# A change to a kernel

A Trainium2 kernel in Tile for eight cores. Each change is traced through the code before it is run; then its result is given, and at the end why.

## The inputs

From the reference program:

~~~python
kernel_name = 'mk_vit_tower_d1_tok_img256_4c2545'
~~~

The reference program's inputs, by name, type and shape, before any split over the cores:

~~~text
x: bfloat16 [16, 3, 512, 512]
L0_tok_W: bfloat16 [256, 768]
L0_tok_b: bfloat16 [256]
L0_attn_w_qkv: bfloat16 [256, 768]
L0_attn_w_out: bfloat16 [256, 256]
L0_attn_b_out: bfloat16 [256]
L0_attn_kan_a: bfloat16 [256]
L0_attn_kan_b: bfloat16 [256]
L0_ffn_sW1: bfloat16 [256, 256]
L0_ffn_sb1: bfloat16 [256]
L0_ffn_sW2: bfloat16 [256, 128]
L0_ffn_sb2: bfloat16 [128]
L0_ffn_sW3: bfloat16 [128, 256]
L0_ffn_sb3: bfloat16 [256]
L0_ffn_eW1: bfloat16 [4, 256, 128]
L0_ffn_eb1: bfloat16 [4, 128]
L0_ffn_eW2: bfloat16 [4, 128, 64]
L0_ffn_eb2: bfloat16 [4, 64]
L0_ffn_eW3: bfloat16 [4, 64, 256]
L0_ffn_eb3: bfloat16 [4, 256]
L0_ffn_gW: bfloat16 [256, 4]
L0_ffn_gb: bfloat16 [4]
~~~

## The kernel

This version passes the check below. Parts that the changes do not touch are left out, as marked.

~~~python
import itertools
from collections import deque
import numpy as np
import ml_dtypes
import concourse.tile as tile
from concourse import bass, mybir
from concourse.kernels.custom_comms.mesh import tile_mesh_allgather_device
F32 = mybir.dt.float32
BF16 = mybir.dt.bfloat16
F16 = mybir.dt.float16
I16 = mybir.dt.int16
I32 = mybir.dt.int32
ACTF = mybir.ActivationFunctionType
ALU = mybir.AluOpType
AX = mybir.AxisListType
PSUM = bass.MemoryType.PSUM
NTOK = 1024
CW = 512
CSC = 65536.0 / (4.0 * np.pi)
WSC = 16.0
MR = 1.5 * 2.0**23 * 2048.0
SINSC = float(2.0 * np.pi / 65536.0 * (1.0 - 1e-6))
PSC = 32.0 ** -0.5
EPS = 1e-5
def input_shard_spec():
    return {"x": (("core_a", "core_b", "hbm"), None, None, None)}
def _consts():
# ... lines 28 to 69 left out
    tri = np.tile((np.arange(4)[None, :] < np.arange(4)[:, None]).astype(np.float32).reshape(1, 16), (128, 4))
    mask = np.concatenate([mask.reshape(128, 32), isl, tri], axis=1)
    blk = np.zeros((128, 128), np.float32)
# ... lines 73 to 80 left out
class K:
    def __init__(self, tc, ins, out, dev):
        self.tc, self.nc, self.ins, self.out, self.dev = tc, tc.nc, ins, out, dev
        self.lag = deque()
    def pa(self):
        return self.psa.tile([128, 1024], F32, name="pa")
    def pd(self):
        return self.psd.tile([128, 512], F32, name="pd")
    def mm(self, out, lhsT, rhs, start, stop):
        for ct in range(lhsT.shape[-1] // 32):
            c = slice(32 * ct, 32 * ct + 32)
            self.nc.tensor.matmul(out[c], lhsT=lhsT[:, c], rhs=rhs, start=start, stop=stop,
                                  tile_position=(0, 32 * ct), skip_group_check=True)
    def pump(self, n=1):
        for _ in range(n):
            if self.lag:
                self.lag.popleft()()
    def setup(self):
        nc, ins, C = self.nc, self.ins, self.const
        cs = _consts()
        shapes = dict(ident=BF16, mag=F16, ru=F16, rv=F16, rr=BF16, mask=F32, rep=BF16, sel=BF16, blk=BF16)
        self.t = t = {n: C.tile(list(cs[n].shape), d, name="c_" + n) for n, d in shapes.items()}
        def table(n, eng):
            eng.dma_start(out=t[n][:], in_=nc.inline_tensor(cs[n], name="tab_" + n)[:, :])
        wn, wq = [v[:].rearrange("p a b -> p (a b)")[:, 0:1536].rearrange("p (t k) -> p t k", t=2) for v in self.vt]
        tokb = C.tile([128, 2], BF16, name="tokb")
        ab = C.tile([16, 2, 8, 2], BF16, name="ab")
        self.ones256 = C.tile([128, 128], BF16, name="ones256")
# ... lines 109 to 129 left out
        for _ in range(9):
            nc.tensor.matmul(pw[:], lhsT=self.ones256[:], rhs=warm, start=True, stop=True)
        self.wt = C.tile([96, 8, 2, 128], BF16, name="wt")
        idn = self.id3[:, 0, 0:128]
        wn2 = self.kT[1][:].rearrange("p a b -> p (a b)")[:, 0:1536].rearrange("p (t x i r) -> p t x i r", t=2, x=8, i=2)
        for et, cp in ((0, nc.vector.tensor_copy), (1, nc.scalar.copy)):
            cp(wn2[:, et, :, :, :], wn[:, et, :].rearrange("p (r x i) -> p x i r", x=8, i=2))
        for q in range(2):
            ps = self.pd()
            pb = ps[0:96, :].bitcast(BF16).rearrange("p (x t f) -> p x t f", x=4, t=2)
            for x in range(4):
                for et in range(2):
                    src = wn2[:, et, 4 * q + x, :, :].rearrange("p i r -> p (i r)")
                    nc.tensor.transpose(pb[:, x, et, :], src, idn)
            nc.vector.tensor_copy(self.wt[:, 4 * q:4 * q + 2, :, :], pb[:, 0:2, :, :])
            nc.scalar.copy(self.wt[:, 4 * q + 2:4 * q + 4, :, :], pb[:, 2:4, :, :])
        for _ in range(8):
            nc.tensor.matmul(pw[:], lhsT=self.ones256[:], rhs=warm, start=True, stop=True)
        self.tokb = C.tile([128, 2], F32, name="f_tokb")
        nc.vector.tensor_copy(self.tokb[:], tokb[:])
        self.epst = C.tile([128, 1], F32, name="epst")
        nc.vector.memset(self.epst[:], EPS)
        self.lncs = C.tile([128, 1], F32, name="lncs")
        nc.vector.memset(self.lncs[:], float(np.log(CSC / WSC)))
        self.row4096 = C.tile([128, 512], F16, name="row4096")
        nc.vector.memset(self.row4096[:], 4096.0)
        o = self.ones128 = C.tile([128, 128], BF16, name="ones128")
        nc.vector.memset(o[:], 1.0)
        self.ones32, self.onesr, self.onesr16 = o[:, 0:32], o[0:1, :], o[0:16, :]
        self.wq = C.tile([128, 2, 256], F16, name="wq")
        self.wkd = C.tile([128, 2, 4, 2, 2, 32], F16, name="wkd")
        self.wk = C.tile([128, 2, 256], F16, name="wk")
        self.wv = C.tile([128, 2, 256], F16, name="wv")
        self.wks = C.tile([128, 2, 2, 4, 3, 4, 8], F16, name="wks")
        nc.vector.memset(self.wks[:], 0.0)
        self.wq_in = wq
        self.ab = ab
    def scale_k(self):
        nc, wq = self.nc, self.wq_in
        for et in range(2):
            for tt in range(2):
                src = wq[:, et, 256 + 128 * tt:256 + 128 * tt + 128].rearrange("p (j s r) -> p j s r", j=4, s=4)
                for x in range(2):
                    nc.vector.tensor_scalar_mul(self.wks[:, et, tt, :, x, :, :].rearrange("p s j r -> p j s r"), src, WSC)
    def scale_rest(self):
        nc, wq = self.nc, self.wq_in
        for et in range(2):
            for m in range(2):
                nc.vector.tensor_scalar_mul(
                    self.wkd[:, et, :, :, m, :].rearrange("p h j d -> p (h j) d"),
                    wq[:, et, 256:512].rearrange("p (h d) -> p h d", d=32), WSC)
        for et in range(2):
            for tt in range(2):
                src = wq[:, et, 256 + 128 * tt:256 + 128 * tt + 128].rearrange("p (j s r) -> p j s r", j=4, s=4)
                nc.vector.tensor_scalar_mul(
                    self.wk[:, et, 128 * tt:128 * tt + 128].rearrange("p (s j r) -> p j s r", s=4, j=4), src, -WSC)
            nc.vector.tensor_scalar_mul(self.wv[:, et, :], wq[:, et, 512:768], WSC)
            nc.vector.tensor_scalar_mul(self.wq[:, et, :], wq[:, et, 0:256], WSC)
    def setup2(self):
        nc, ins, C = self.nc, self.ins, self.const
        todo = []
        def vec(name, pat, shape):
            b = C.tile(shape, BF16, name="b_" + name)
            nc.gpsimd.dma_start(out=b[:], in_=pat)
            f = C.tile(shape, F32, name="f_" + name)
            todo.append((f, b))
            return f
        def wload(name, pat, shape):
            b = C.tile(shape, BF16, name="w_" + name)
            nc.gpsimd.dma_start(out=b[:], in_=pat)
            return b
        nc.gpsimd.dma_start(out=self.t["blk"][:], in_=nc.inline_tensor(_consts()["blk"], name="tab_blk")[:, :])
        nc.gpsimd.dma_start(out=self.t["sel"][:], in_=nc.inline_tensor(_consts()["sel"], name="tab_sel")[:, :])
        self.wo = wload("wo", ins["L0_attn_w_out"][:, :].rearrange("(t p) k -> p t k", p=128), [128, 2, 256])
        with nc.allow_non_contiguous_dma("small bias vectors"):
            self.bout = vec("bout", ins["L0_attn_b_out"][:].rearrange("(t p) -> p t", p=128), [128, 2])
            self.sb1 = vec("sb1", ins["L0_ffn_sb1"][:].rearrange("(t p) -> p t", p=128), [128, 2])
            self.sb2 = vec("sb2", ins["L0_ffn_sb2"][:].rearrange("(t p) -> p t", p=128), [128, 1])
            self.eb1 = vec("eb1", ins["L0_ffn_eb1"][:, :].rearrange("e p -> p e"), [128, 4])
            self.eb2 = vec("eb2", ins["L0_ffn_eb2"][:, :].rearrange("(r e) f -> (e f) r", e=2), [128, 2])
        self.sw1 = wload("sw1", ins["L0_ffn_sW1"][:, :].rearrange("(t p) k -> p t k", p=128), [128, 2, 256])
        self.sw2 = wload("sw2", ins["L0_ffn_sW2"][:, :].rearrange("(t p) k -> p t k", p=128), [128, 2, 128])
        self.sw3 = wload("sw3", ins["L0_ffn_sW3"][:, :], [128, 256])
        self.ew1 = C.tile([128, 4, 2, 128], BF16, name="ew1")
        self.ew2 = C.tile([128, 4, 64], BF16, name="ew2")
        self.ew3 = C.tile([128, 2, 256], BF16, name="ew3")
        for e in range(4):
            nc.gpsimd.dma_start(out=self.ew1[:, e, :, :], in_=ins["L0_ffn_eW1"][e, :, :].rearrange("(t p) k -> p t k", p=128))
            nc.gpsimd.dma_start(out=self.ew2[:, e, :], in_=ins["L0_ffn_eW2"][e, :, :])
            nc.gpsimd.dma_start(out=self.ew3[64 * (e % 2):64 * (e % 2) + 64, e // 2, :], in_=ins["L0_ffn_eW3"][e, :, :])
        self.gw = wload("gw", ins["L0_ffn_gW"][:, :].rearrange("(t p) k -> p t k", p=128), [128, 2, 4])
        self.gb = wload("gb", ins["L0_ffn_gb"][:].rearrange("(o k) -> o k", o=1), [1, 4])
        self.b3 = C.tile([5, 256], BF16, name="b3")
        nc.gpsimd.dma_start(out=self.b3[0:4, :], in_=ins["L0_ffn_eb3"][:, :])
        nc.gpsimd.dma_start(out=self.b3[4:5, :], in_=ins["L0_ffn_sb3"][:].rearrange("(o k) -> o k", o=1))
        for f, b in todo:
            nc.gpsimd.tensor_copy(f[:], b[:])
    def kan_weights(self):
        nc, ab, C, W = self.nc, self.ab, self.const, self.const
        if True:
            aa = W.tile([16, 2, 16], F32, name="aa")
            abf = ab[:].rearrange("p n q r -> p (n q r)")
            nc.vector.scalar_tensor_tensor(aa[:].rearrange("p n w -> p (n w)"), abf, -1.0, abf, ALU.mult, ALU.max)
            mn = W.tile([16, 16], F32, name="mn")
            nc.vector.tensor_tensor(mn[:], aa[:, 0, :], aa[:, 1, :], ALU.min)
            nc.vector.tensor_tensor(aa[:, 0, :], aa[:, 0, :], aa[:, 1, :], ALU.max)
            nc.vector.scalar_tensor_tensor(mn[:], mn[:], 0.41422, aa[:, 0, :], ALU.mult, ALU.add)
            nc.vector.tensor_reduce(aa[:, 1, 0:1], mn[:], AX.X, ALU.add)
            kb = W.tile([16, 1], BF16, name="kb")
            nc.vector.tensor_scalar_mul(kb[:], aa[:, 1, 0:1], 1.03 * PSC)
            fr = W.tile([16, 2, 2, 8], F32, name="fr")
            nc.vector.tensor_tensor(fr[:, 0, :, :], ab[:, :, :, 1], ab[:, :, :, 0], ALU.add)
            nc.vector.tensor_tensor(fr[:, 1, :, :], ab[:, :, :, 1], ab[:, :, :, 0], ALU.subtract)
            fq = W.tile([16, 2, 2, 2, 4], F32, name="fq")
            for b in range(4):
                hi, lo = fr[:, :, :, 4 + b], fr[:, :, :, 3 - b]
                nc.vector.tensor_tensor(fq[:, :, 0, :, b], hi, lo, ALU.add)
                nc.vector.tensor_tensor(fq[:, :, 1, :, b], hi, lo, ALU.subtract)
            gc = W.tile([16, 2, 2, 2, 4], BF16, name="gc")
            for tA in range(2):
                for tC in range(2):
                    for tB in range(2):
                        n = tA + tB + tC
                        x = 1 if n % 2 == 0 else 0
                        nc.vector.tensor_scalar_mul(gc[:, tA, tC, tB, :], fq[:, tC, tB, x, :], 1.0 if n < 2 else -1.0)
            yield
            ps = self.pd()
            nc.tensor.matmul(ps[:, 0:1], lhsT=self.onesr16[:], rhs=kb[:], start=True, stop=True)
            self.kb = C.tile([128, 1], F32, name="kbound")
            nc.vector.tensor_copy(self.kb[:], ps[:, 0:1])
            ps = self.pd()
            for tA in range(2):
                nc.tensor.matmul(ps[:, 0:16], lhsT=self.t["rep"][:, 128 * tA:128 * tA + 128],
                                 rhs=gc[:, tA, :, :, :].rearrange("p c b q -> p (c b q)"),
                                 start=(tA == 0), stop=(tA == 1))
            self.wT = C.tile([128, 2, 32], BF16, name="wT")
            mk = self.t["mask"][:, 0:32].rearrange("p (g v) -> p g v", g=4)
            for m in range(2):
                src = ps[:, 8 * m:8 * m + 8].rearrange("p (o v) -> p o v", o=1).to_broadcast([128, 4, 8])
                nc.vector.tensor_tensor(self.wT[:, m, :].rearrange("p (g v) -> p g v", g=4), mk, src, ALU.mult)
    def load_x(self, b, c, engs):
        xt = self.big.tile([128, 16, 512], BF16, name="big")
        x = self.ins["x"]
        n = 0
        for ch in range(3):
            src = x[b, ch, 256 * c:256 * c + 256, :].rearrange("(n y) w -> y n w", y=16)
            for r, w in ((16 * ch, 0), (48 + 16 * ch, 1)):
                engs[n % len(engs)].dma_start(out=xt[r:r + 16, :, 0:512 - w], in_=src[:, :, w:])
                n += 1
        self.xt[b, c] = xt
    def embed(self, b, c, hb=None):
        nc = self.nc
        xt = self.xt[b, c]
        sl = slice(CW * c, CW * c + CW)
        for et in range(2):
            ps = self.pd()
            for i in range(8):
                self.mm(ps[:].rearrange("p (n w) -> p n w", n=16), self.wt[:, i, et, :],
                        xt[0:96, :, :].rearrange("p n (w x) -> p n w x", x=16)[:, :, :, 2 * i], i == 0, i == 7)
                yield
            if hb is not None:
                nc.scalar.activation(hb[:, et, :], ps[:], ACTF.Identity, bias=self.tokb[:, et:et + 1])
            nc.vector.tensor_scalar_add(self.h[b][:, et, sl], ps[:], self.tokb[:, et:et + 1])
        yield
    def ln(self, h, hb, n, bias, fast, have=False):
        nc, wk = self.nc, self.work
        if not have:
            if fast:
                nc.scalar.copy(hb, h)
                yield
            else:
                nc.gpsimd.tensor_copy(hb, h)
                yield
                yield
            yield
        pm = self.pd()
        for et in range(2):
            self.mm(pm[:, 0:n], self.ones256[:], hb[:, et, :], et == 0, et == 1)
        hc = wk.tile([128, 2, CW], F32, name="hc")
        sq = wk.tile([128, 2, CW], BF16, name="sq")
        for et in range(2):
            nc.vector.tensor_tensor(hc[:, et, 0:n], h[:, et, :], pm[:, 0:n], ALU.subtract)
            if fast:
                nc.scalar.activation(sq[:, et, 0:n], hc[:, et, 0:n], ACTF.Square)
            else:
                nc.vector.tensor_tensor(sq[:, et, 0:n], hc[:, et, 0:n], hc[:, et, 0:n], ALU.mult)
        for _ in range(4):
            yield
        pv = self.pd()
        for et in range(2):
            self.mm(pv[:, 0:n], self.ones256[:], sq[:, et, 0:n], et == 0, et == 1)
        yield
        lv = wk.tile([128, CW], F32, name="lv")
        nc.scalar.activation(lv[:, 0:n], pv[:, 0:n], ACTF.Ln, bias=self.epst[:])
        rs = lv
        if bias is None:
            nc.scalar.activation(rs[:, 0:n], lv[:, 0:n], ACTF.Exp, scale=-0.5)
        else:
            nc.scalar.activation(rs[:, 0:n], lv[:, 0:n], ACTF.Exp, scale=-0.5, bias=bias[:])
        yield
        self.lnout = hc, rs
    def ln1(self, b, c, fast, hb=None):
        nc, wk = self.nc, self.work
        sl = slice(CW * c, CW * c + CW)
        have = hb is not None
        if not have:
            hb = wk.tile([128, 2, CW], BF16, name="hb", bufs=2)
        yield from self.ln(self.h[b][:, :, sl], hb[:], CW, self.lncs, fast, have)
        hc, rs = self.lnout
        xn = wk.tile([128, 2, CW], F16, name="xn", bufs=2)
        for et in range(2):
            nc.vector.tensor_tensor(xn[:, et, :], hc[:, et, :], rs[:], ALU.mult)
        self.xn[b, c] = xn
        yield
    def kproj_direct(self, b, c):
        nc, wk = self.nc, self.work
        sl = slice(CW * c, CW * c + CW)
        xn = self.xn[b, c]
        ck = self.t["mag"][:, 256:352]
        for t in range(2):
            for s in range(4):
                ps = self.pd()
                for et in range(2):
                    self.mm(ps[0:96, :], self.wks[:, et, t, s, :, :, :].rearrange("p x j r -> p (x j r)"), xn[:, et, :], et == 0, False)
                    yield
                self.mm(ps[0:96, :], ck, self.row4096[:], False, True)
                y = ps[0:96, :].bitcast(I16).rearrange("p (n s) -> p n s", s=2)[:, :, 0]
                hi = wk.tile([128, CW], F16, name="hi", bufs=2)
                nc.vector.tensor_scalar(hi[0:96, :], y, MR, MR, ALU.add, ALU.subtract)
                nc.vector.scalar_tensor_tensor(self.ys[t][0:96, s, sl], y, self.isl[0:96, 0:1], hi[0:96, :], ALU.mult, ALU.subtract)
                yield
    def kproj(self, b, c, fast):
        nc, wk = self.nc, self.work
        sl = slice(CW * c, CW * c + CW)
        xn = self.xn[b, c]
        engs = [nc.sync, nc.gpsimd] if fast else [nc.sync]
        n = 0
        for t in range(2):
            ps = self.pd()
            for et in range(2):
                self.mm(ps[:], self.wk[:, et, 128 * t:128 * t + 128], xn[:, et, :], et == 0, False)
                yield
            self.mm(ps[:], self.t["mag"][:, 0:128], self.row4096[:], False, True)
            y = ps[:].bitcast(I16).rearrange("p (n s) -> p n s", s=2)[:, :, 0]
            hi = wk.tile([128, CW], F16, name="hi", bufs=2)
            lo = wk.tile([128, CW], F16, name="lo", bufs=2)
            nc.vector.tensor_scalar(hi[:], y, MR, MR, ALU.add, ALU.subtract)
            nc.vector.tensor_tensor(lo[:], hi[:], y, ALU.subtract)
            ys = self.ys[t]
            for s in range(4):
                for x, q in ((0, hi), (1, lo)):
                    engs[n % len(engs)].dma_start(out=ys[32 * x:32 * x + 32, s, sl], in_=q[32 * s:32 * s + 32, :])
                    n += 1
            yield
    def qv(self, b, c, fast):
        nc = self.nc
        sl = slice(CW * c, CW * c + CW)
        xn = self.xn[b, c]
        for t in range(2):
            ps = self.pd()
            for et in range(2):
                self.mm(ps[:], self.wq[:, et, 128 * t:128 * t + 128], xn[:, et, :], et == 0, et == 1)
                yield
            qc = self.work.tile([128, CW], BF16, name="qc", bufs=4)
            nc.vector.tensor_scalar_mul(qc[:], ps[:], 1.0 / CSC)
            qa = self.work.tile([128, CW], BF16, name="qa")
            nc.vector.tensor_scalar(qa[:].bitcast(I16), qc[:].bitcast(I16), 0x7FFF, None, ALU.bitwise_and)
            for j in range(4):
                for m in range(2):
                    r = 64 * (j % 2) + 32 * m
                    nc.sync.dma_start(out=self.qz[b][r:r + 32, 4 * t + j, sl], in_=qc[32 * j:32 * j + 32, :])
            yield
            ps = self.pd()
            self.mm(ps[:], self.t["blk"][:], qa[:], True, True)
            nc.vector.tensor_reduce(self.fl[b][:, 2 * c + t:2 * c + t + 1], ps[:], AX.X, ALU.max)
            yield
        for p2 in range(2):
            ps = self.pd()
            for i in range(2):
                kt = 2 * p2 + i
                for et in range(2):
                    self.mm(ps[:, 256 * i:256 * i + 256], xn[:, et, 128 * kt:128 * kt + 128], self.wv[:, et, :], i == 0 and et == 0, et == 1)
                yield
            nc.vector.tensor_scalar_mul(self.vt[b][:, 4 * c + 2 * p2:4 * c + 2 * p2 + 2, :], ps[:].rearrange("p (i f) -> p i f", i=2), 1.0 / CSC)
            yield
    def mc(self, b, c):
        nc = self.nc
        sl = slice(CW * c, CW * c + CW)
        xn = self.xn[b, c]
        for hp2 in range(2):
            pc = self.pa()
            for i in range(2):
                hp = 2 * hp2 + i
                o = pc[:, CW * i:CW * i + CW]
                for et in range(2):
                    self.mm(o, self.wkd[:, et, hp, :, :, :].rearrange("p j m d -> p (j m d)"), xn[:, et, :], et == 0, False)
                self.mm(o, self.t["mag"][:, 128:256], self.row4096[:], False, True)
            y = pc[:].bitcast(I16).rearrange("p (h n s) -> p h n s", h=2, s=2)[:, :, :, 0]
            nc.scalar.activation(self.kT[b][:, 2 * hp2:2 * hp2 + 2, sl], y, ACTF.Sin, scale=SINSC)
            self.pump()
            yield
    def sin_tile(self, pp, name, bufs):
        o = self.uvp.tile([128, 2, CW], BF16, name=name, bufs=bufs)
        y = pp[:].bitcast(I16).rearrange("p (h n s) -> p h n s", h=2, s=2)[:, :, :, 0]
        self.nc.scalar.activation(o[:], y, ACTF.Sin, scale=SINSC)
        return o
    def kan(self, b):
        nc = self.nc
        ru = self.t["ru"][:].rearrange("p (j k f) -> p j k f", j=4, k=2)
        rv = self.t["rv"][:].rearrange("p (j f) -> p j f", j=4)
        rr = self.t["rr"][:].rearrange("p (s f) -> p s f", s=2)
        def T(P, st, g, jj, m):
            v, u = st["v"], st["u"]
            Tt = self.pd()
            for sp in range(2):
                for k in range(2):
                    q = 64 * sp + 32 * k
                    nc.tensor.matmul(Tt[q:q + 32, :], lhsT=self.wT[:, m, :], rhs=u[sp, k][:, jj, :],
                                     start=True, stop=True, tile_position=(0, q))
            z = self.zp.tile([128, CW], BF16, name="z")
            nc.vector.tensor_tensor(z[:], Tt[:], v[:, jj, :], ALU.mult)
            st["z", jj, m] = z
        def R(blk, st, g, hp, sl):
            if g == 0:
                blk["P"] = self.pd()
            P = blk["P"]
            for jj in range(2):
                for m in range(2):
                    q = 32 * (2 * jj + m)
                    nc.tensor.matmul(P[q:q + 32, :], lhsT=rr[:, g, :], rhs=st["z", jj, m][:],
                                     start=(g == 0), stop=(g == 1), tile_position=(0, q), skip_group_check=True)
            if g == 1:
                nc.vector.tensor_tensor(self.kT[b][:, hp, sl], P[:], self.kT[b][:, hp, sl], ALU.mult)
        for c in range(2):
            sl = slice(CW * c, CW * c + CW)
            for hp in range(4):
                t, j0 = hp // 2, 2 * (hp % 2)
                ys = self.ys[t]
                blk = {}
                for g in range(2):
                    st = {"u": {}}
                    for x in range(5):
                        pp = self.pa()
                        sp, k = divmod(max(x - 1, 0), 2)
                        for jj in range(2):
                            for ct in range(4):
                                if x == 0:
                                    w, y = rv[0:96, j0 + jj, 32 * (ct % 2):32 * (ct % 2) + 32], ys[0:96, 2 * g + ct // 2, sl]
                                else:
                                    w, y = ru[0:96, j0 + jj, k, 32 * ct:32 * ct + 32], ys[0:96, 2 * g + sp, sl]
                                nc.tensor.matmul(pp[32 * ct:32 * ct + 32, CW * jj:CW * jj + CW], lhsT=w, rhs=y,
                                                 start=True, stop=True, tile_position=(0, 32 * ct))
                        if x == 0:
                            st["v"] = self.sin_tile(pp, "vb", 2)
                        else:
                            st["u"][sp, k] = self.sin_tile(pp, "ub", 8)
                        self.pump()
                        yield
                    for jj in range(2):
                        for m in range(2):
                            self.lag.append(lambda st=st, g=g, jj=jj, m=m: T(None, st, g, jj, m))
                    self.lag.append(lambda blk=blk, st=st, g=g, hp=hp, sl=sl: R(blk, st, g, hp, sl))
    def attn(self, b):
        nc = self.nc
        def AV(blk, p, kt, t):
            if kt == 0:
                blk["av"] = self.pd()
            av = blk["av"]
            v4 = lambda x: x[:].rearrange("p j (h q) -> p j h q", h=2)
            for hl in range(2):
                for jj in range(2):
                    j = 2 * hl + jj
                    h = 4 * t + j
                    nc.tensor.matmul(av[32 * j:32 * j + 32, 0:256], lhsT=self.vt[b][:, kt, 32 * h:32 * h + 32], rhs=v4(p)[:, jj, hl, :],
                                     start=(kt == 0), stop=(kt == 7), tile_position=(0, 32 * j), skip_group_check=True)
            for hl in range(2):
                for jj in range(2):
                    j = 2 * hl + jj
                    nc.tensor.matmul(av[32 * j:32 * j + 32, 256:512], lhsT=self.ones32c[b][:], rhs=v4(p)[:, jj, hl, :],
                                     start=False, stop=(kt == 7), tile_position=(0, 32 * j), skip_group_check=True)
            if kt == 7:
                rc = self.work.tile([128, 256], F32, name="rc")
                nc.vector.reciprocal(rc[:], av[:, 256:512])
                nc.vector.tensor_tensor(self.oT[b][:, t, blk["qs"]], av[:, 0:256], rc[:], ALU.mult)
                if b == 1:
                    nc.vector.tensor_tensor(self.oT[b][:, t, blk["qs"]], self.oT[b][:, t, blk["qs"]], self.oS[:, t, blk["qs"]], ALU.add)
        self.exp_table()
        for qc in range(4):
            qs = slice(256 * qc, 256 * qc + 256)
            for t in range(2):
                blk = {"qs": qs, "n": 2 * qc + t}
                for kt in range(8):
                    ks = slice(128 * kt, 128 * kt + 128)
                    S = self.pa()
                    for hl in range(2):
                        for jj in range(2):
                            for ct in range(4):
                                nc.tensor.matmul(S[32 * ct:32 * ct + 32, 512 * jj + 256 * hl:512 * jj + 256 * hl + 256],
                                                 lhsT=self.kT[b][:, 2 * t + hl, 128 * kt + 32 * ct:128 * kt + 32 * ct + 32],
                                                 rhs=self.qz[b][:, 2 * (2 * t + hl) + jj, qs],
                                                 start=(hl == 0), stop=True, tile_position=(0, 32 * ct), skip_group_check=True)
                    p = self.uvp.tile([128, 2, CW], BF16, name="ub", bufs=8)
                    nc.scalar.activation(p[:].rearrange("p j q -> p (j q)"), S[:], ACTF.Exp, scale=PSC)
                    self.lag.append(lambda blk=blk, p=p, kt=kt, t=t: AV(blk, p, kt, t))
                    self.pump(max(0, min(2, len(self.lag) - 2)))
                    yield
    def ffn(self, b, off, N, fast=False):
        yield from self.ffn_a(b, off, N, fast)
        yield from self.ffn_b(b, off, N, fast)
    def ffn_a(self, b, off, N, fast=False):
        nc, wk = self.nc, self.work
        nt = N // 128
        sl = slice(off, off + N)
        h2 = wk.tile([128, 2, CW], F32, name="h2")
        hb2 = wk.tile([128, 2, CW], BF16, name="hb", bufs=2)
        for et in range(2):
            ps = self.pd()
            for t in range(2):
                self.mm(ps[:, 0:N], self.wo[:, t, 128 * et:128 * et + 128], self.oT[b][:, t, sl], t == 0, t == 1)
                yield
            nc.vector.scalar_tensor_tensor(h2[:, et, 0:N], ps[:, 0:N], self.bout[:, et:et + 1], self.h[b][:, et, sl], ALU.add, ALU.add)
        yield
        yield from self.ln(h2[:, :, 0:N], hb2[:, :, 0:N], N, None, fast)
        hc, rs = self.lnout
        xn = wk.tile([128, 2, CW], BF16, name="xn2", bufs=2)
        for et in range(2):
# ... lines 556 to 559 left out
        pg = self.pd()
        g3 = pg[:, 0:4 * nt].rearrange("p (n e) -> p n e", n=nt)
        for n in range(nt):
            for et in range(2):
                nc.tensor.matmul(g3[:, n, :], lhsT=xn[:, et, n:N:nt], rhs=self.gw[:, et, :], start=(et == 0), stop=False)
            nc.tensor.matmul(g3[:, n, :], lhsT=self.onesr[:], rhs=self.gb[:], start=False, stop=True)
        yield
        V = nc.vector
        def small(name, shape, d=F32):
            return wk.tile(shape, d, name=name)
        def bc(a):
            return a[:].rearrange("p (n o) -> p n o", o=1).to_broadcast([128, nt, 4])
        mx = small("mx", [128, nt])
        V.tensor_reduce(mx[:], g3, AX.X, ALU.max)
        ex = small("ex", [128, nt, 4])
        V.tensor_tensor(ex[:], g3, bc(mx), ALU.subtract)
        yield
        nc.scalar.activation(ex[:], ex[:], ACTF.Exp)
        sm = small("sm", [128, nt])
        V.tensor_reduce(sm[:], ex[:], AX.X, ALU.add)
        V.reciprocal(sm[:], sm[:])
        pr = small("pr", [128, nt, 4])
        V.tensor_tensor(pr[:], ex[:], bc(sm), ALU.mult)
        cnt = small("cnt", [128, nt, 4])
        gt = small("gt", [128, 4 * nt, 4])
        eq = small("eq", [128, 4 * nt, 4])
        for n in range(nt):
            other = pr[:, n, :].rearrange("p (o e) -> p o e", o=1).to_broadcast([128, 4, 4])
            own = pr[:, n, :].rearrange("p (e o) -> p e o", o=1).to_broadcast([128, 4, 4])
            V.tensor_tensor(gt[:, 4 * n:4 * n + 4, :], other, own, ALU.is_gt)
            V.tensor_tensor(eq[:, 4 * n:4 * n + 4, :], other, own, ALU.is_equal)
        tri = self.t["mask"][:, 33:97].rearrange("p (n e) -> p n e", e=4)[:, 0:4 * nt, :]
        V.tensor_tensor(eq[:], eq[:], tri, ALU.mult)
        V.tensor_tensor(gt[:], gt[:], eq[:], ALU.add)
        V.tensor_reduce(cnt[:].rearrange("p n e -> p (n e)"), gt[:], AX.X, ALU.add)
        V.tensor_scalar(cnt[:], cnt[:], 1.5, None, ALU.is_lt)
        V.tensor_reduce(mx[:], pr[:], AX.X, ALU.max)
        V.tensor_tensor(pr[:], pr[:], bc(mx), ALU.subtract)
        yield
        yield
        nc.scalar.activation(pr[:], pr[:], ACTF.Exp)
        yield "PRE"
        V.tensor_tensor(pr[:], pr[:], cnt[:], ALU.mult)
        V.tensor_reduce(sm[:], pr[:], AX.X, ALU.add)
        V.reciprocal(sm[:], sm[:])
        wt = wk.tile([128, nt, 5], BF16, name="wtt", bufs=2)
        nc.gpsimd.memset(wt[:], 1.0)
        V.tensor_tensor(wt[:, :, 0:4], pr[:], bc(sm), ALU.mult)
        yield
        self.fs[b, off] = hb2, xn, wt
    def ffn_b(self, b, off, N, fast=False):
        nc, wk, V = self.nc, self.work, self.nc.vector
        nt = N // 128
        hb2, xn, wt = self.fs[b, off]
        def evac(o, ps, bias, act):
            if act:
                nc.scalar.activation(o, ps, ACTF.Relu, bias=bias)
            else:
                V.tensor_scalar(o, ps, bias, 0.0, ALU.add, ALU.max)
        s1 = wk.tile([128, 2, CW], BF16, name="s1")
        for q in range(2):
            ps = self.pd()
            for et in range(2):
                self.mm(ps[:, 0:N], self.sw1[:, et, 128 * q:128 * q + 128], xn[:, et, 0:N], et == 0, et == 1)
            evac(s1[:, q, 0:N], ps[:, 0:N], self.sb1[:, q:q + 1], fast == 2)
            yield
        e1s = []
        for e in range(4):
# ... lines 628 to 630 left out
            e1 = wk.tile([128, CW], BF16, name="e1", bufs=4)
            evac(e1[:, 0:N], pe1[:, 0:N], self.eb1[:, e:e + 1], fast)
            e1s.append(e1)
            yield
        pt = self.pd()
        ptb = pt[:].bitcast(BF16)
        for n in range(nt):
            nc.tensor.transpose(ptb[0:5, 128 * n:128 * n + 128], wt[:, n, :], self.id3[:, 0, 0:128])
        wT = wk.tile([5, CW], BF16, name="wTt")
        V.tensor_copy(wT[:, 0:N].rearrange("e (p n) -> e n p", n=nt), ptb[0:5, 0:N].rearrange("e (n p) -> e n p", n=nt))
        yield
        s2 = wk.tile([128, CW], BF16, name="s2")
        ps = self.pd()
# ... lines 644 to 647 left out
        g2 = wk.tile([128, 2, CW], BF16, name="g2")
        e2s = []
        for r in range(2):
# ... lines 651 to 656 left out
            e2 = wk.tile([128, CW], BF16, name="e2", bufs=2)
# ... lines 658 to 667 left out
        for n2 in range(nt // 2):
# ... lines 669 to 686 left out
            yield
    def exp_table(self):
        self.nc.scalar.preload_act_table_set("natural_log_exp_and_others")
    def drive(self, main, fillers, flush=False):
        todo = [[a, z, st, g, 0] for a, z, st, g in fillers]
        n = 0
        for _ in main:
            n += 1
            for f in list(todo):
                a, z, st, g, _n = f
                if n < a:
                    continue
                want = st * (n - a + 1) / (z - a + 1) if n < z else 1e9
                while f[4] < want:
                    f[4] += 1
                    try:
                        next(g)
                    except StopIteration:
                        todo.remove(f)
                        break
        if flush:
            self.flush()
        for f in todo:
            for _ in f[3]:
                pass
    def flag(self, b):
        nc, wk, C = self.nc, self.work, self.const
        mx = wk.tile([128, 1], F32, name="flm")
        nc.vector.tensor_reduce(mx[:], self.fl[b][:, 0:4], AX.X, ALU.max)
        nc.vector.tensor_scalar(mx[:], mx[:], self.kb[:, 0:1], None, ALU.mult)
        bad = wk.tile([128, 1], BF16, name="flb")
        nc.vector.tensor_scalar(bad[:], mx[:], 64.0, None, ALU.is_le)
        yield
        ps = self.pd()
        self.mm(ps[:, 0:1], self.ones128[:], bad[:], True, True)
        u = C.tile([128, 1], F32, name=f"unsafe{b}")
        nc.vector.tensor_scalar(u[:], ps[:, 0:1], 127.5, None, ALU.is_lt)
        cz = wk.tile([128, 1], F32, name="flz")
        nc.vector.tensor_scalar(cz[:], ps[:, 0:1], 127.5, 2.0**-64, ALU.is_ge, ALU.max)
        ic = C.tile([128, 1], F32, name=f"unscale{b}")
        nc.vector.tensor_scalar(ic[:], u[:], PSC * 2.0**64, PSC, ALU.mult, ALU.max)
        big = wk.tile([128, 1], F32, name="flg")
        nc.vector.tensor_scalar(big[:], u[:], 2.0**96, 1.0, ALU.mult, ALU.max)
        nc.vector.tensor_scalar(self.ones32c[b][:], self.ones32[:], big[:, 0:1], None, ALU.mult)
        for k in range(4):
            q = self.qz[b][:, 2 * k:2 * k + 2, :]
            nc.vector.tensor_scalar(q, q, cz[:, 0:1], None, ALU.mult)
        self.uns[b], self.unscale[b] = u, ic
        yield
    def guard(self):
        nc = self.nc
        cnt = self.const.tile([1, 1], I32, name="cnt_unsafe")
        nc.vector.tensor_tensor(cnt[:], self.uns[0][0:1, :], self.uns[1][0:1, :], ALU.add)
        rv = nc.values_load(cnt[0:1, 0:1], min_val=0, max_val=2)
        with self.tc.If(rv > 0):
            self.attn_max(0)
            for _ in self.ffn(0, 0, 512):
                pass
            self.attn_max(1)
    def attn_max(self, b):
        nc, wk = self.nc, self.work
        for h in range(8):
            for qt in range(8):
                qs = slice(128 * qt, 128 * qt + 128)
                S = self.pa()
                for k in range(2):
                    nc.tensor.matmul(S[:, 512 * k:512 * k + 512], lhsT=self.qz[b][:, h, qs], rhs=self.kT[b][:, h // 2, 512 * k:512 * k + 512], start=True, stop=True)
                mx = wk.tile([128, 1], F32, name="fmx")
                nc.vector.tensor_reduce(mx[:], S[:], AX.X, ALU.max)
                nc.vector.tensor_scalar(mx[:], mx[:], self.unscale[b][:, 0:1], -1.0, ALU.mult, ALU.mult)
                p = self.uvp.tile([128, 2, CW], BF16, name="ub", bufs=8)
                pf = p[:].rearrange("p j q -> p (j q)")
                sm = wk.tile([128, 1], F32, name="fsm")
# ... lines 760 to 764 left out
                for kt in range(8):
                    nc.tensor.transpose(tb[:, 128 * kt:128 * kt + 128], pf[:, 128 * kt:128 * kt + 128], self.id3[:, 0, 0:128])
                pT = self.uvp.tile([128, 2, CW], BF16, name="ub", bufs=8)
                pTf = pT[:].rearrange("p j q -> p (j q)")
                nc.vector.tensor_copy(pTf, tb)
                o = self.pd()
                r = slice(32 * (h % 4), 32 * (h % 4) + 32)
                for kt in range(8):
                    nc.tensor.matmul(o[r, 0:128], lhsT=self.vt[b][:, kt, 32 * h:32 * h + 32], rhs=pTf[:, 128 * kt:128 * kt + 128],
                                     start=(kt == 0), stop=(kt == 7), tile_position=(0, r.start))
                if b == 0:
                    nc.vector.tensor_copy(self.oT[b][r, h // 4, qs], o[r, 0:128])
                else:
                    nc.vector.tensor_scalar(self.oS[r, h // 4, qs], o[r, 0:128], self.uns[b][r, 0:1], None, ALU.mult)
    def until(self, gen, mark):
        for x in gen:
            yield
            if x == mark:
                return
    def flush(self):
        while self.lag:
            self.pump()
    def run(self):
        tc, nc = self.tc, self.nc
        P = lambda n, b: tc.sbuf_pool(name=n, bufs=b)
        Q = lambda n, b: tc.psum_pool(name=n, bufs=b)
        with (P("const", 1) as self.const, P("pers", 1) as pers, P("big", 2) as self.big,
              Q("psa", 2) as self.psa, Q("psd", 4) as self.psd):
            self.xt, self.xn, self.fs = {}, {}, {}
            t8 = lambda n: pers.tile([128, 4, NTOK], BF16, name=n)
            self.h = [pers.tile([128, 2, NTOK], F32, name=f"h{b}") for b in range(2)]
            self.vt = [pers.tile([128, 8, 256], BF16, name=f"vt{b}") for b in range(2)]
            self.ys = [pers.tile([128, 4, NTOK], F16, name=f"ys{t}") for t in range(2)]
            self.kT = [t8("kT0"), t8("kT1")]
            pe_act = {mybir.EngineType.PE, mybir.EngineType.Activation}
            self.uns, self.unscale = {}, {}
            self.oS = pers.tile([128, 2, NTOK], BF16, name="oS")
            self.ones32c = [pers.tile([128, 32], BF16, name=f"ones32c{b}") for b in range(2)]
            self.fl = [pers.tile([128, 16], F32, name=f"fl{b}") for b in range(2)]
            self.qz = [pers.tile([128, 8, NTOK], BF16, name="qz0"), None]
            run = lambda *gs: [None for g in gs for _ in g]
            ch = itertools.chain
            def step(g, n):
                for _ in range(n):
                    next(g)
            with P("work", 1) as self.work, P("uvp", 1) as self.uvp, P("zp", 5) as self.zp:
                with tc.manual_schedule(engines=pe_act):
                    with tc.manual_schedule(engines={mybir.EngineType.DVE}):
                        self.setup()
                        self.isl = self.t["mask"][:, 32:33]
                        nc.gpsimd.memset(self.qz[0][:], 0.0)
                        self.setup2()
                        nc.gpsimd.memset(self.oS[:], 0.0)
                        hb0 = [self.work.tile([128, 2, CW], BF16, name="hb", bufs=2) for _ in range(2)]
                        run(self.embed(0, 0, hb0[0]))
                        self.load_x(1, 0, [nc.sync])
                        a, e1 = self.ln1(0, 0, True, hb0[0]), self.embed(0, 1, hb0[1])
                        step(a, 1)
                        self.scale_k()
                        kw = self.kan_weights()
                        step(kw, 1)
                        step(e1, 8)
                        step(a, 6)
                        self.scale_rest()
                        kp = self.kproj_direct(0, 0)
                        run(e1, kw)
                        self.load_x(1, 1, [nc.sync])
                        run(a)
                        a = self.ln1(0, 1, True, hb0[1])
                        step(kp, 6)
                        step(a, 1)
                        step(kp, 6)
                        run(a)
                    self.phases(kp, run, ch)
    def phases(self, kp, run, ch):
        nc = self.nc
        self.drive(ch(self.mc(0, 0), self.kan(0)),
                   [(1, 8, 13, kp), (8, 20, 7, self.kproj(0, 1, True)), (20, 24, 3, self.mc(0, 1)),
                    (12, 40, 18, self.embed(1, 0)), (40, 62, 18, self.embed(1, 1)),
                    (24, 50, 15, self.qv(0, 0, False)), (50, 78, 15, self.qv(0, 1, False)), (79, 81, 3, self.flag(0))])
        qk = self.big.tile([128, 16, 512], BF16, name="big")
        self.qz[1] = qk[:].rearrange("p (h i) n -> p h (i n)", i=2)
        nc.gpsimd.memset(self.qz[1], 0.0)
        orr = self.big.tile([128, 16, 512], BF16, name="big")
        orr = orr[:].rearrange("p (i h) (n) -> p i (h n)", i=4)
        self.oT = [orr[:, i, :].rearrange("p (t n) -> p t n", t=2) for i in range(2)]
        self.res = [orr[:, 2 + i, :].rearrange("p (n f) -> p n f", n=8) for i in range(2)]
        f00 = self.ffn(0, 0, 512)
        self.drive(self.attn(0),
                   [(1, 10, 11, self.ln1(1, 0, False)), (11, 17, 7, self.kproj(1, 0, False)),
                    (12, 21, 11, self.ln1(1, 1, False)), (22, 28, 7, self.kproj(1, 1, False)),
                    (18, 40, 15, self.qv(1, 0, False)), (40, 60, 15, self.qv(1, 1, False)), (61, 63, 3, self.flag(1)),
                    (36, 62, 23, self.until(f00, "PRE"))])
        self.drive(ch(self.mc(1, 0), self.mc(1, 1), self.kan(1)), [(3, 60, 26, f00)], True)
        self.guard()
        self.send(0, 0, 512)
        snd = lambda b, o, n: self.act(lambda: self.send(b, o, n))
        self.drive(self.attn(1), [(1, 17, 24, self.ffn_a(0, 512, 512)), (18, 34, 26, ch(self.ffn_b(0, 512, 512), snd(0, 512, 512))),
                                  (36, 50, 24, self.ffn_a(1, 0, 512)), (51, 64, 26, ch(self.ffn_b(1, 0, 512), snd(1, 0, 512))),
                                  (52, 64, 24, self.ffn_a(1, 512, 256))], True)
        self.drive(self.ffn_a(1, 768, 256, True), [(1, 18, 21, ch(self.ffn_b(1, 512, 256, 2), snd(1, 512, 256)))])
        run(self.ffn_b(1, 768, 256, True))
        self.send(1, 768, 256)
    def act(self, f):
        f()
        yield
    def send(self, b, off, N):
        tc, nc = self.tc, self.nc
        nt = N // 128
        src = self.res[b][:, off // 128:off // 128 + nt, :].rearrange("p n e -> p (n e)")
        if self.dev:
            nc.sync.dma_start(out=self.out[b, off:off + N, :].rearrange("(p n) e -> p (n e)", n=nt), in_=src)
            return
        grp = [list(range(8))]
        dst = self.out[:, :, :].rearrange("(r b) t e -> b r t e", b=2)[b, :, off:off + N, :].rearrange("r (p n) e -> r p (n e)", n=nt)
        if b == 1:
            flat = lambda x: x[:].rearrange("p h n -> p (h n)").bitcast(BF16)
# ... lines 882 to 886 left out
        every = nc.dram_tensor(f"every{b}_{off}", [8, 128, nt * 256], BF16)
        mine = nc.dram_tensor(f"mine{b}_{off}", [128, nt * 256], BF16)
        nc.sync.dma_start(out=mine[:, :], in_=src)
        tile_mesh_allgather_device(tc, every[:, :, :], mine[:, :], replica_groups=grp)
        nc.sync.dma_start(out=dst, in_=every[:, :, :])
def body(tc, ins, out, dev=False):
    K(tc, ins, out, dev).run()
def kernel(tc, ins, outs):
    body(tc, ins, outs[0])
~~~

## The check

Each version is built for the chip and then run in the instruction-level simulator with its race detector on. The run must end, and the outputs must be finite and agree with the reference within bounds. A version can fail by a data race, a semaphore race, a deadlock, NaN or inf, wrong values, a read of memory that it has not written, or a refusal by the build. The simulator fills memory that was never written with NaN and refuses most reads of bytes that still belong to an earlier tile. Tile gives a tile its slot at its first write; tiles of one tag take their slots in the order in which the code first writes them, while other ready work may be reordered; a deadlock over slots is found when the kernel is built.

## Change 1, to the kernel above

~~~diff
--- before.py
+++ after.py
@@ -175,16 +175,16 @@
         nc, wq = self.nc, self.wq_in
         for et in range(2):
             for m in range(2):
-                nc.vector.tensor_scalar_mul(
+                nc.gpsimd.tensor_scalar_mul(
                     self.wkd[:, et, :, :, m, :].rearrange("p h j d -> p (h j) d"),
                     wq[:, et, 256:512].rearrange("p (h d) -> p h d", d=32), WSC)
         for et in range(2):
             for tt in range(2):
                 src = wq[:, et, 256 + 128 * tt:256 + 128 * tt + 128].rearrange("p (j s r) -> p j s r", j=4, s=4)
-                nc.vector.tensor_scalar_mul(
+                nc.gpsimd.tensor_scalar_mul(
                     self.wk[:, et, 128 * tt:128 * tt + 128].rearrange("p (s j r) -> p j s r", s=4, j=4), src, -WSC)
-            nc.vector.tensor_scalar_mul(self.wv[:, et, :], wq[:, et, 512:768], WSC)
-            nc.vector.tensor_scalar_mul(self.wq[:, et, :], wq[:, et, 0:256], WSC)
+            nc.gpsimd.tensor_scalar_mul(self.wv[:, et, :], wq[:, et, 512:768], WSC)
+            nc.gpsimd.tensor_scalar_mul(self.wq[:, et, :], wq[:, et, 0:256], WSC)
     def setup2(self):
         nc, ins, C = self.nc, self.ins, self.const
         todo = []
@@ -289,9 +289,12 @@
                 yield
             if hb is not None:
                 nc.scalar.activation(hb[:, et, :], ps[:], ACTF.Identity, bias=self.tokb[:, et:et + 1])
-            nc.vector.tensor_scalar_add(self.h[b][:, et, sl], ps[:], self.tokb[:, et:et + 1])
-        yield
-    def ln(self, h, hb, n, bias, fast, have=False):
+            if hb is not None and c == 1:
+                nc.scalar.activation(self.h[b][:, et, sl], ps[:], ACTF.Identity, bias=self.tokb[:, et:et + 1])
+            else:
+                nc.vector.tensor_scalar_add(self.h[b][:, et, sl], ps[:], self.tokb[:, et:et + 1])
+        yield
+    def ln(self, h, hb, n, bias, fast, have=False, switch=False):
         nc, wk = self.nc, self.work
         if not have:
             if fast:
@@ -320,6 +323,8 @@
             self.mm(pv[:, 0:n], self.ones256[:], sq[:, et, 0:n], et == 0, et == 1)
         yield
         lv = wk.tile([128, CW], F32, name="lv")
+        if switch:
+            self.exp_table()
         nc.scalar.activation(lv[:, 0:n], pv[:, 0:n], ACTF.Ln, bias=self.epst[:])
         rs = lv
         if bias is None:
@@ -328,13 +333,13 @@
             nc.scalar.activation(rs[:, 0:n], lv[:, 0:n], ACTF.Exp, scale=-0.5, bias=bias[:])
         yield
         self.lnout = hc, rs
-    def ln1(self, b, c, fast, hb=None):
+    def ln1(self, b, c, fast, hb=None, switch=False):
         nc, wk = self.nc, self.work
         sl = slice(CW * c, CW * c + CW)
         have = hb is not None
         if not have:
             hb = wk.tile([128, 2, CW], BF16, name="hb", bufs=2)
-        yield from self.ln(self.h[b][:, :, sl], hb[:], CW, self.lncs, fast, have)
+        yield from self.ln(self.h[b][:, :, sl], hb[:], CW, self.lncs, fast, have, switch)
         hc, rs = self.lnout
         xn = wk.tile([128, 2, CW], F16, name="xn", bufs=2)
         for et in range(2):
@@ -502,11 +507,15 @@
                     h = 4 * t + j
                     nc.tensor.matmul(av[32 * j:32 * j + 32, 0:256], lhsT=self.vt[b][:, kt, 32 * h:32 * h + 32], rhs=v4(p)[:, jj, hl, :],
                                      start=(kt == 0), stop=(kt == 7), tile_position=(0, 32 * j), skip_group_check=True)
-            for hl in range(2):
-                for jj in range(2):
-                    j = 2 * hl + jj
-                    nc.tensor.matmul(av[32 * j:32 * j + 32, 256:512], lhsT=self.ones32c[b][:], rhs=v4(p)[:, jj, hl, :],
-                                     start=False, stop=(kt == 7), tile_position=(0, 32 * j), skip_group_check=True)
+            sums = [(p, kt == 7)] if b == 1 else [(blk["ps", kt - 2], False)] if kt in (3, 5, 7) else []
+            if b == 0 and kt == 7:
+                sums.append((blk["ps", 7], True))
+            for pp, last in sums:
+                for hl in range(2):
+                    for jj in range(2):
+                        j = 2 * hl + jj
+                        nc.tensor.matmul(av[32 * j:32 * j + 32, 256:512], lhsT=self.ones32c[b][:], rhs=v4(pp)[:, jj, hl, :],
+                                         start=False, stop=last, tile_position=(0, 32 * j), skip_group_check=True)
             if kt == 7:
                 rc = self.work.tile([128, 256], F32, name="rc")
                 nc.vector.reciprocal(rc[:], av[:, 256:512])
@@ -530,6 +539,11 @@
                                                  start=(hl == 0), stop=True, tile_position=(0, 32 * ct), skip_group_check=True)
                     p = self.uvp.tile([128, 2, CW], BF16, name="ub", bufs=8)
                     nc.scalar.activation(p[:].rearrange("p j q -> p (j q)"), S[:], ACTF.Exp, scale=PSC)
+                    if b == 0 and kt % 2 == 1:
+                        ps = self.uvp.tile([128, 2, CW], BF16, name="vb", bufs=2)
+                        nc.gpsimd.tensor_tensor(ps[:], blk["p"][:], p[:], ALU.add)
+                        blk["ps", kt] = ps
+                    blk["p"] = p
                     self.lag.append(lambda blk=blk, p=p, kt=kt, t=t: AV(blk, p, kt, t))
                     self.pump(max(0, min(2, len(self.lag) - 2)))
                     yield
@@ -583,11 +597,10 @@
         cnt = small("cnt", [128, nt, 4])
         gt = small("gt", [128, 4 * nt, 4])
         eq = small("eq", [128, 4 * nt, 4])
-        for n in range(nt):
-            other = pr[:, n, :].rearrange("p (o e) -> p o e", o=1).to_broadcast([128, 4, 4])
-            own = pr[:, n, :].rearrange("p (e o) -> p e o", o=1).to_broadcast([128, 4, 4])
-            V.tensor_tensor(gt[:, 4 * n:4 * n + 4, :], other, own, ALU.is_gt)
-            V.tensor_tensor(eq[:, 4 * n:4 * n + 4, :], other, own, ALU.is_equal)
+        other = pr[:].rearrange("p n (o e) -> p n o e", o=1).to_broadcast([128, nt, 4, 4])
+        own = pr[:].rearrange("p n (e o) -> p n e o", o=1).to_broadcast([128, nt, 4, 4])
+        V.tensor_tensor(gt[:].rearrange("p (n a) e -> p n a e", n=nt), other, own, ALU.is_gt)
+        V.tensor_tensor(eq[:].rearrange("p (n a) e -> p n a e", n=nt), other, own, ALU.is_equal)
         tri = self.t["mask"][:, 33:97].rearrange("p (n e) -> p n e", e=4)[:, 0:4 * nt, :]
         V.tensor_tensor(eq[:], eq[:], tri, ALU.mult)
         V.tensor_tensor(gt[:], gt[:], eq[:], ALU.add)
@@ -812,6 +825,7 @@
                     with tc.manual_schedule(engines={mybir.EngineType.DVE}):
                         self.setup()
                         self.isl = self.t["mask"][:, 32:33]
+                        self.scale_rest()
                         nc.gpsimd.memset(self.qz[0][:], 0.0)
                         self.setup2()
                         nc.gpsimd.memset(self.oS[:], 0.0)
@@ -825,23 +839,18 @@
                         step(kw, 1)
                         step(e1, 8)
                         step(a, 6)
-                        self.scale_rest()
                         kp = self.kproj_direct(0, 0)
                         run(e1, kw)
                         self.load_x(1, 1, [nc.sync])
                         run(a)
-                        a = self.ln1(0, 1, True, hb0[1])
                         step(kp, 6)
-                        step(a, 1)
-                        step(kp, 6)
-                        run(a)
-                    self.phases(kp, run, ch)
-    def phases(self, kp, run, ch):
+                    self.phases(kp, self.ln1(0, 1, True, hb0[1], True), run, ch)
+    def phases(self, kp, ln01, run, ch):
         nc = self.nc
         self.drive(ch(self.mc(0, 0), self.kan(0)),
-                   [(1, 8, 13, kp), (8, 20, 7, self.kproj(0, 1, True)), (20, 24, 3, self.mc(0, 1)),
-                    (12, 40, 18, self.embed(1, 0)), (40, 62, 18, self.embed(1, 1)),
-                    (24, 50, 15, self.qv(0, 0, False)), (50, 78, 15, self.qv(0, 1, False)), (79, 81, 3, self.flag(0))])
+                   [(1, 5, 6, itertools.islice(kp, 6)), (3, 12, 9, ln01), (8, 18, 13, kp), (19, 27, 7, self.kproj(0, 1, True)), (30, 35, 3, self.mc(0, 1)),
+                    (19, 42, 18, self.embed(1, 0)), (43, 64, 18, self.embed(1, 1)),
+                    (28, 53, 15, self.qv(0, 0, False)), (54, 78, 15, self.qv(0, 1, False)), (79, 81, 3, self.flag(0))])
         qk = self.big.tile([128, 16, 512], BF16, name="big")
         self.qz[1] = qk[:].rearrange("p (h i) n -> p h (i n)", i=2)
         nc.gpsimd.memset(self.qz[1], 0.0)
~~~

### Trace

1. Hunks in order.
   - `scale_rest`: the scalings into `wkd`, `wk`, `wv`, `wq` go from VectorE to GpSimd.
   - `embed`: for `hb` given and `c == 1`, `h` is written by ScalarE.
   - `ln`, `ln1`: a `switch` argument adds `exp_table()` before Ln.
   - `AV`: the row-sum matmuls (av columns 256:512) for b=0 use pair sums `blk["ps", k]`.
   - `attn`: a GpSimd add writes `ps` in tag "vb" (2 slots).
   - `ffn_a`: the per-n compares become two 4-D ones on `gt`, `eq`.
   - `run`: `scale_rest` comes early; six kp steps and `ln1(0, 1)` go to `phases`.
   - `phases`: the filler windows move.

2. Can GpSimd run the scalings, and do the source bytes exist? The source `wq` is a view of `vt[1]` and the outputs are const-pool tiles, all SBUF, so the Trainium skill's PSUM ban is not touched. The call stands after `setup()`, which assigns `self.wq_in`; the load itself is among the left-out lines of setup. `scale_k` only reads the same bytes. `vt[1]` is next written by `qv(1, ...)` in the attn(0) drive, and Tile tracks that write after read. The targets are first read by `mc`, `kproj` and `qv`, all in phases.

3. `embed(0, 1, hb0[1])`: ScalarE reads PSUM `ps` twice and writes bf16 `hb` and F32 `h[0][:, et, 512:1024]`. The formula is the same (ps plus tokb). `run(e1, kw)` finishes both et before phases, so `ln01` has a writer for `h` and for `hb0[1]`.

4. Do the Sin calls survive the new table load? `exp_table()` stands before Ln on ScalarE, and a later `sin_tile` needs another set. The skill's ScalarE page says a compiler pass puts a load before each activation that needs one. The printed code also runs `mc(1, 0)` Sin after attn's `exp_table()` with no explicit load between, so the order is a cost rather than a stale table.

5. kp counts. `kproj_direct` yields 3 times per (t, s), 24 in all. `step(kp, 6)` leaves t=0, s=0 and s=1 written. `mc(0, 0)` takes main steps 1 and 2; `kan` starts at step 3 with g=0, reading s=0 and 1: present. g=1 starts at step 8 and reads s=2 and 3. The islice filler (1, 5, 6) gives 2 trips at n=1 (want 1.2), and at n=5 it runs to its end: 12 yields in total, so s=2 and 3 are traced by n=5. islice takes no seventh item. The remaining 12 run in (8, 18, 13). Head pair hp=2, the first reader of `ys[1]`, starts at step 23. Every write precedes its read in trace order.

6. `ln01` has 7 yields in (3, 12, 9) and is drained by n=12, setting `xn[0, 1]`. Its users start later: `kproj(0, 1)` at 19, `mc(0, 1)` at 30, `qv(0, 1)` at 54. `kan` c=1 starts at step 43; kproj ends at 27 and mc at 35, so `ys` columns 512 on and `kT` are written before use. `flag(0)` at 79 follows qv's end at 78. `self.lnout` has one user in this drive.

7. Can the four "pd" slots lock up? PE order is manual, so tiles held across yields count. At n=8 to 12: kp's ps, ln01's pv, a Tt, with P arriving at 12. At 19 to 27: kproj, embed, P, leaving one slot that rotates for T. At 28 to 53: qv, embed, P, again one free. kproj drains at 27 before qv starts at 28, and embed(1, 0) ends at 42 before embed(1, 1) at 43. Never are four held by unfinished chains. The `hc`, `sq`, `lv` single slots were released by `ln1(0, 0)`, finished by `run(a)`.

8. The "vb" slots in attn(0). At the start lag holds 5 entries (T, T, T, T, R). Step 0 grows it to 6 and pumps 2; step 1 pumps 2; step 2 pumps R and AV0; step 3 pumps AV1. From then on step kt pumps AV(kt-2). ps1 takes the slot of the older kan v, whose T calls ended in kan; ps3 takes the newer one, free after step 1. ps5 is traced at step 5 before `self.pump` issues AV3, the only reader of ps1. Does this stop for ever?

9. The add for ps5 waits for AV3 on PE. AV3 needs p3, `vt` and ps1, and stands on PE right after S(5); none depends on ps5. ps7 likewise waits for AV5, which reads ps3. AV7 reads ps5 and ps7, and the next block's ps1 waits for AV7, issued at step 9. The edges run AV3 to ps5, AV5 to ps7, AV7 to next ps1: a chain, no cycle. p4 and p5 stay held meanwhile, but "ub" has 8 slots. GpSimd's other work such as the `hb` copies is free of manual order, and PE consumers ahead of AV3 depend on copies traced earlier. At the end AV6 and AV7 are pumped by `mc(1, 0)`'s two pumps, before kan(1)'s first "vb" write.

10. Row-sum arithmetic. `kt in (3, 5, 7)` uses ps1, ps3, ps5, and kt=7 appends ps7 with stop: all eight p once. Columns 256:512 now get their first write at kt=3 with `start=False`. The start matmul at kt=0 cleared the bits of the whole bank in each 32-row quadrant, by the skill's PSUM page, so the first sum overwrites and the rest add. Each j owns a quadrant and no other start occurs in that bank. Rounding a pair sum to bf16 costs at most about 2^-8 relative per term. For b=1 the list is `[(p, kt == 7)]`, as before.

11. `ffn_a`: other[n, a, e] = pr[n, e] and own = pr[n, a], written at row 4n+a, the same map as the removed loop. Each operand has three free dims with nt at most 4; `s3s3d3_tt` takes three 3-D patterns, and the partition dim is counted apart by the SBUF page. Legal.

12. No tile was added to a new tag, so space is unchanged. The riskiest new access is the "vb" write of ps5 over ps1; AV3's independence of ps5, through `blk["ps", kt - 2]`, closes it. Residual doubt lies in the builder's handling of that inverted slot wait and of the 4-D compares. The forecast is a pass.

Verdict before the run: it passes the check (chance of passing: 83 in 100).

### Result

The version passed the check.

## Why change 1 passed

A near version deadlocked:

~~~text
concourse.bass_interp.DeadlockException: Deadlock detected!
Tile big_2542 (needed by I-2543, InstMemset from kernel.py::856) is waiting for a slot of tag 'big' (without tag= or offset=, a tile's tag is its name) of pool 'big' (bufs=2); all of that tag's slots are held by big_376, big_531.
Tile pd_1166 (needed by I-1167, InstMatmult from kernel.py::452) is waiting for a slot of tag 'pd' (without tag= or offset=, a tile's tag is its name) of pool 'psd' (bufs=4); all of that tag's slots are held by pd_1078, pd_1117, pd_1145, pd_1150.
If the tiles on a line above must be live at the same time, raise bufs= for their tag or give some of them another tag.
[cut]
~~~

From that version to this one:

~~~diff
--- before.py
+++ after.py
@@ -849,7 +849,7 @@
         nc = self.nc
         self.drive(ch(self.mc(0, 0), self.kan(0)),
-                   [(1, 5, 6, itertools.islice(kp, 6)), (3, 12, 9, ln01), (8, 20, 13, kp), (20, 28, 7, self.kproj(0, 1, True)), (30, 35, 3, self.mc(0, 1)),
-                    (12, 40, 18, self.embed(1, 0)), (40, 62, 18, self.embed(1, 1)),
-                    (24, 50, 15, self.qv(0, 0, False)), (50, 78, 15, self.qv(0, 1, False)), (79, 81, 3, self.flag(0))])
+                   [(1, 5, 6, itertools.islice(kp, 6)), (3, 12, 9, ln01), (8, 18, 13, kp), (19, 27, 7, self.kproj(0, 1, True)), (30, 35, 3, self.mc(0, 1)),
+                    (19, 42, 18, self.embed(1, 0)), (43, 64, 18, self.embed(1, 1)),
+                    (28, 53, 15, self.qv(0, 0, False)), (54, 78, 15, self.qv(0, 1, False)), (79, 81, 3, self.flag(0))])
         qk = self.big.tile([128, 16, 512], BF16, name="big")
         self.qz[1] = qk[:].rearrange("p (h i) n -> p h (i n)", i=2)
~~~

The tightest place is the four "pd" slots while `kan(0)` runs with its fillers on a PE order that `manual_schedule` fixes. Rule, from the task text and the message: a tile gets its slot at its first write, and a fifth "pd" tile waits until one is released.

In the near version take main step 24. `R` for g=0 of hp=1 took P at step 22, kept until step 27. `kproj(0, 1)` in (20, 28, 7) has made 4 calls by n=23, so its t=1 tile is half summed. `embed(1, 0)` in (12, 40, 18) makes its 9th call at n=24 and opens its et=1 tile. `qv(0, 0)` in (24, 50, 15) makes its first call. Four are held; step 25 pumps a `T`, whose matmul precedes on PE everything that would finish them. The message fits: by the diff's headers, the `pd_1166` matmul is the one in `T`, and four pd tiles hold the slots. Matching them to P, kproj, embed and qv in number order is likely. The `big` wait of the `qz[1]` memset is likely a consequence, since unfinished embeds hold their x tiles.

Here `(19, 27, 7, self.kproj(0, 1, True))` drains at 27 and `(28, 53, 15, self.qv(0, 0, False))` starts at 28, so at most kproj or qv, embed and P are held, and one slot serves `T`.

The trace in hindsight. The forecast was right. Step 7 decided it: it counted the held "pd" tiles per window and saw that kproj ends before qv starts, which is exactly what the near version lacked. Step 12 put the greatest risk in the "vb" slots; steps 8 and 9 close that place correctly, but the tighter margin was step 7's single free slot. The result settles the doubts left open in step 12: the build accepted the slot wait of ps5 on `AV` at kt=3 and the 4-D compares. Step 2 rested on left-out lines of `setup` for the load of `wq`; the pass leaves no fault there in the simulator. How either behaves on a chip is not run.

To carry over. When filler windows over a shared PSUM tag are moved under a fixed PE order, count at each main step the tiles kept open across yields, the main generator's accumulator included. One slot must stay free for the next short-lived tile.
